# Moving the one-hot compare of the scatter steps through a two-bank PSUM buffer

A Trainium2 kernel in raw Bass, reviewed for correctness before it was run.

## The reference

~~~python
import numpy as np
import jax
import jax.numpy as jnp
def _softmax(x, axis=-1):
    return jax.nn.softmax(x, axis=axis)
def _gelu(x):
    return jax.nn.gelu(x, approximate=True)
def _silu(x):
    return jax.nn.silu(x)
def _sigmoid(x):
    return jax.nn.sigmoid(x)
def _layernorm(x, axis=-1, eps=1e-05):
    m = jnp.mean(x, axis=axis, keepdims=True)
    v = jnp.var(x, axis=axis, keepdims=True)
    return (x - m) / jnp.sqrt(v + eps)
def _scatter_add(tgt, idx, src, axis=0):
    return tgt.at[idx].add(src)
def _segment_sum(src, seg, n):
    return jax.ops.segment_sum(src, seg, n)
kernel_name = 'mk_gnn_resnorm_d1_gnn_r8_859a8e'
def setup_inputs(seed: int=0):
    np.random.seed(seed)
    _w = jnp.asarray
    def _rec_inputs():
        import jax
        import jax.numpy as jnp
        _gk = jax.random.key(seed)
        x = -0.0003713 + 1 * jax.random.normal(jax.random.fold_in(_gk, 1), (12500, 128), jnp.float32)
        src = jax.random.randint(jax.random.fold_in(_gk, 2), (200000,), 0, 12500, jnp.int32)
        dst = jax.random.randint(jax.random.fold_in(_gk, 3), (200000,), 0, 12500, jnp.int32)
        _o = jnp.argsort(dst, stable=True)
        src = src[_o]
        dst = dst[_o]
        edge_type_8 = jax.random.randint(jax.random.fold_in(_gk, 12), (200000,), 0, 8, jnp.int32)
        return (x, src, dst, edge_type_8)
    x, src, dst, edge_type_8 = _rec_inputs()
    def _L0_gnn_setup():
        import jax, jax.numpy as jnp
        import numpy as np
        N_NODES = 12500
        N_EDGES = 200000
        HIDDEN = 128
        N_REL = 8
        N_BASES = 8
        N_LAYERS = 2
        def _rgcn_conv(x, src, dst, et, basis, comp, root, bias):
            W = jnp.einsum('rb,bio->rio', comp, basis)
            xw = jnp.einsum('ni,rio->nro', x, W)
            msgs = xw[src, et]
            seg = dst * N_REL + et
            summed = jax.ops.segment_sum(msgs, seg, num_segments=N_NODES * N_REL)
            cnt = jax.ops.segment_sum(jnp.ones((msgs.shape[0],), x.dtype), seg, num_segments=N_NODES * N_REL)
            mean = summed / jnp.maximum(cnt, 1.0)[:, None]
            agg = mean.reshape(N_NODES, N_REL, HIDDEN).sum(axis=1)
            return agg + x @ root + bias
        key = jax.random.key(seed)
        ks = jax.random.split(key, 8)
        x = jax.random.normal(ks[0], (N_NODES, HIDDEN), dtype=jnp.float32)
        edge_index = jax.random.randint(ks[1], (2, N_EDGES), 0, N_NODES, dtype=jnp.int64)
        edge_type = jax.random.randint(ks[2], (N_EDGES,), 0, N_REL, dtype=jnp.int64)
        s = 1.0 / np.sqrt(HIDDEN)
        basis = jax.random.normal(ks[3], (N_LAYERS, N_BASES, HIDDEN, HIDDEN), dtype=jnp.float32) * s
        comp = jax.random.normal(ks[4], (N_LAYERS, N_REL, N_BASES), dtype=jnp.float32) * (1.0 / np.sqrt(N_BASES))
        root = jax.random.normal(ks[5], (N_LAYERS, HIDDEN, HIDDEN), dtype=jnp.float32) * s
        bias = jnp.zeros((N_LAYERS, HIDDEN), dtype=jnp.float32)
        return {'x': x, 'edge_index': edge_index, 'edge_type': edge_type, 'basis': basis, 'comp': comp, 'root': root, 'bias': bias}
    _L0_gnn_all = _L0_gnn_setup()
    _L0_gnn_in = {k: v for k, v in _L0_gnn_all.items() if k in ('basis', 'comp', 'root', 'bias')}
    del _L0_gnn_all
    return {'x': x, 'src': src, 'dst': dst, 'edge_type_8': edge_type_8, 'L0_gnn_basis': _L0_gnn_in['basis'], 'L0_gnn_comp': _L0_gnn_in['comp'], 'L0_gnn_root': _L0_gnn_in['root'], 'L0_gnn_bias': _L0_gnn_in['bias']}
def reference(x, src, dst, edge_type_8, L0_gnn_basis, L0_gnn_comp, L0_gnn_root, L0_gnn_bias):
    import jax
    import jax.numpy as jnp
    def _L0_gnn_ref(x, edge_index, edge_type, basis, comp, root, bias):
        import jax, jax.numpy as jnp
        import numpy as np
        N_NODES = 12500
        N_EDGES = 200000
        HIDDEN = 128
        N_REL = 8
        N_BASES = 8
        N_LAYERS = 2
        def _rgcn_conv(x, src, dst, et, basis, comp, root, bias):
            W = jnp.einsum('rb,bio->rio', comp, basis)
            xw = jnp.einsum('ni,rio->nro', x, W)
            msgs = xw[src, et]
            seg = dst * N_REL + et
            summed = jax.ops.segment_sum(msgs, seg, num_segments=N_NODES * N_REL)
            cnt = jax.ops.segment_sum(jnp.ones((msgs.shape[0],), x.dtype), seg, num_segments=N_NODES * N_REL)
            mean = summed / jnp.maximum(cnt, 1.0)[:, None]
            agg = mean.reshape(N_NODES, N_REL, HIDDEN).sum(axis=1)
            return agg + x @ root + bias
        src, dst = (edge_index[0], edge_index[1])
        h = x
        for l in range(N_LAYERS):
            h_new = _rgcn_conv(h, src, dst, edge_type, basis[l], comp[l], root[l], bias[l])
            h_new = jax.nn.relu(h_new)
            h = h_new + h
        return h
    edge_index = jnp.stack([src, dst])
    x = _layernorm(x + _L0_gnn_ref(x, edge_index, edge_type_8, L0_gnn_basis, L0_gnn_comp, L0_gnn_root, L0_gnn_bias), axis=-1)
    return x
_drawn_inputs = setup_inputs
def setup_inputs(seed=0):
    import zlib
    import numpy as np
    out = dict(_drawn_inputs(seed))
    spreads = {'L0_gnn_bias': (0.0, 0.1)}
    factors = {}
    for name, (base, spread) in spreads.items():
        noise = np.random.default_rng([zlib.crc32(name.encode()), seed]).standard_normal(out[name].shape)
        drawn = base * np.exp(spread * noise) if base else spread * noise
        out[name] = jnp.asarray(drawn.astype(out[name].dtype))
    for name, factor in factors.items():
        out[name] = (out[name] * factor).astype(out[name].dtype)
    return out
~~~

## The kernel before

This version passed the check below.

Parts that the change does not touch are left out, as marked.

~~~python
import numpy as np
import concourse.bass as bass
from concourse import mybir
from concourse.alu_op_type import AluOpType as ALU
from contextlib import ExitStack
F32 = mybir.dt.float32
I32 = mybir.dt.int32
BF16 = mybir.dt.bfloat16
ACT = mybir.ActivationFunctionType
P = 128
EPS = 1e-5
COUNT_BITS = 4095
TRUE_BY_SCHEDULE = "the schedule on the chip takes them from counts of tiles and windows, bounded by the shapes"
def build(nc, x, srcT, src_tail, etT, et_tail, dst_ends, dst, et, basis, comp, root, bias, out):
    N, H = x.shape
    E = dst.shape[0]
    LAYERS, RELS, BASES = comp.shape
    R = 128
    TILES = -(-E // R)
    FULL = E // R
    TAIL = E - FULL * R
    assert TAIL
    PACK = 5
    PACK_EDGES = PACK * R
    PACKS = -(-TILES // PACK)
    FULL_PACKS = E // PACK_EDGES
    assert FULL_PACKS == PACKS - 1
    PAD = PACKS * PACK_EDGES - E
    WIN = P
    WINDOWS = -(-N // WIN)
    TURN = 8
    TURNS = -(-(PACKS + WINDOWS - 1) // TURN)
    STEPS = TURNS * TURN
    GROUPS = -(-STEPS // P)
    RING = 100
    HALF = RING // 2
    FLIGHT = 20
    GROUP = 10
    LAG = RING - FLIGHT
    IN_RING = RING // PACK
    assert RING % PACK == 0
    ROUNDS = TILES // RING
    REST = TILES - ROUNDS * RING
    assert REST and ROUNDS >= 4 and HALF % GROUP == 0 and GROUP % PACK == 0
    ROWS = 125
    COLS = E // ROWS
    assert ROWS * COLS == E
    TROWS = -(-PACKS // P)
    TLAST = PACKS - (TROWS - 1) * P
    CH = 512
    CHUNKS = -(-N // CH)
    SPAN = 2
    assert SPAN * P >= P + WINDOWS
    BIG = 100000.0
    assert max(PACKS, STEPS + 1) <= COUNT_BITS
    NODE_TILES = -(-N // P)
    STAGES = 6
    HOTS = 4
    assert TURN % HOTS == 0
    def width(c):
        return min(CH, N - c * CH)
    def parts(c):
        return [(k, min(P, width(c) - k)) for k in range(0, width(c), P)]
    def pieces(c):
        whole = width(c) // P * P
        return [q for q in ((0, P, whole), (whole, width(c) - whole, H)) if q[1] and q[2]]
    keys = nc.dram_tensor("keys", (PACKS, PACK_EDGES), F32).ap()
    counts = nc.dram_tensor("counts", (PACKS, PACK_EDGES), F32).ap()
    products = [nc.dram_tensor(f"products{n}", (N * RELS, H), F32).ap() for n in range(LAYERS)]
    idxT = nc.dram_tensor("idxT", (R, TILES), I32).ap()
    step_pack = nc.dram_tensor("step_pack", (GROUPS * P, 2), I32).ap()
    step_col = nc.dram_tensor("step_col", (GROUPS * P, 1), I32).ap()
    pack_step = nc.dram_tensor("pack_step", (TROWS * P, 1), I32).ap()
    with ExitStack() as ctx:
        def sb(name, shape, dt=F32):
            return ctx.enter_context(nc.sbuf_tensor(name, shape, dt))
        def sem(name):
            return ctx.enter_context(nc.semaphore(name))
        hT = sb("hT", [P, N])
        aggT = sb("aggT", [P, (WINDOWS + 1) * WIN])
        ring = sb("ring", [P, RING * P])
        relnorm = sb("relnorm", [P, 2, PACK, STEPS])
        W = sb("W", [P, LAYERS, RELS * H])
        onehot = sb("onehot", [P, HOTS * PACK, P])
        S = sb("S", [P, 2, 8 * P])
        rows = sb("rows", [P, HOTS * PACK, P])
        misc = rows
        idx_rest = sb("idx_rest", [P, REST], I32)
        iota = misc[:, 0:SPAN, :].rearrange("p k c -> p (k c)")
        seg_order = sb("seg_order", [P, P])
        ident = sb("ident", [P, P])
        ones = misc[:, SPAN, :]
        compB = misc[:, SPAN + 1, 0:LAYERS * RELS * BASES]
        part = sb("part", [P, 1])
        step_no = sb("step_no", [P, GROUPS])
        tile_base = sb("tile_base", [P, TROWS])
        rootW = sb("rootW", [P, LAYERS, H])
        biasT = sb("biasT", [P, LAYERS])
        idx = sb("idx", [P, 2, HALF], I32)
        sched_i = sb("sched_i", [TROWS, P], I32)
        before = sb("before", [TROWS, TROWS])
        carry = sb("carry", [TROWS, 1])
        offT = sb("offT", [P, TROWS])
        one_dd = sb("one_dd", [P, TROWS, 3], BF16)
        dd = sb("dd", [P, TROWS])
        found = sb("found", [P, GROUPS, 3])
        tmpg = sb("tmpg", [P, 3, GROUPS])
        win128 = sb("win128", [P, GROUPS])
        idxg = sb("idxg", [P, GROUPS], I32)
        stile = sb("stile", [P, GROUPS, 2], I32)
        scol = sb("scol", [P, GROUPS], I32)
        first_last = sb("first_last", [P, 4])
        ends = misc[:, SPAN + 2, 0:2 * RELS]
        bounds = misc[:, SPAN + 2, 2 * RELS:6 * RELS]
        init = misc[:, SPAN + 2, 6 * RELS:8 * RELS]
        NB = 8
        stats = W[:, 0, 0:NB * 24].rearrange("p (q i k) -> p q i k", q=NB, k=6)
        moments = W[:, 0, NB * 24:NB * 32].rearrange("p (q i k) -> p q i k", q=NB, k=2)
        rstd = W[:, 0, NB * 32:NB * 44].rearrange("p (q k i) -> p q k i", q=NB, k=3)
        epsc = sb("epsc", [P, 1])
        bank = [ctx.enter_context(nc.psum_tensor(f"bank{i}", [P, 512], F32)) for i in range(8)]
        carry_psum, turned_psum = bank[3][0:TROWS, 256:257], bank[3][:, 264:264 + 2 * TROWS]
        seg_psum = bank[7][:, 0:P]
        a = 0
        def carve(n):
            nonlocal a
            v = aggT[0:ROWS, a:a + n]
            a += n
            return v
        dst_f = carve(COLS + 2)
        et_f = carve(COLS)
        keep = carve(COLS + 1)
        mine = carve(COLS)
        pair_f = aggT[0:ROWS, N - 2 * COLS:N]
        dst_i, et_i = dst_f.bitcast(I32), et_f.bitcast(I32)
        total = dst_f[:, 0:COLS]
        key, count = pair_f[:, 0:COLS], pair_f[:, COLS:2 * COLS]
        tile_nodes = aggT[0:TROWS, a:a + 2 * P].bitcast(I32).rearrange("p (k j) -> p k j", k=2)
        tile_win = aggT[0:TROWS, a + 2 * P:a + 4 * P].rearrange("p (k j) -> p k j", k=2)
        sched = aggT[0:TROWS, a + 4 * P:a + 8 * P].rearrange("p (k j) -> p k j", k=4)
        assert a + 8 * P <= N - 2 * COLS
        spare = relnorm[:, :, :, :].rearrange("p t k s -> p (t k s)")
        stage = ring[:, 0:STAGES * RELS * H].rearrange("p (s c) -> p s c", s=STAGES)
        at = STAGES * RELS * H
        mask = ring[:, at:at + TROWS * SPAN * P // 2].bitcast(BF16).rearrange("p (b s) -> p b s", b=TROWS)
        at += TROWS * SPAN * P // 2
        ones_bf = ring[:, at:at + P // 2].bitcast(BF16)
        at += P // 2
        src_all = ring[:, at:at + TILES].bitcast(I32)
        et_all = ring[:, at + TILES:at + 2 * TILES].bitcast(I32)
        assert at + 2 * TILES <= RING * P
        diag = spare[:, 0:8 * P].rearrange("p (k c) -> p k c", c=P)
        at = 8 * P
        boundT = spare[0:RELS, at:at + 4 * P].rearrange("p (k c) -> p k c", k=4)
        runT = spare[0:RELS, at + 4 * P:at + 8 * P].rearrange("p (k c) -> p k c", k=4)
        assert at + 8 * P <= 2 * PACK * STEPS
        basis_sb = onehot[:, 0:LAYERS * BASES, :].rearrange("p (l b) o -> p l b o", l=LAYERS)
        x_in = S[:, :, :].rearrange("p a (b c) -> p (a b) c", b=2)
        rows_out = x_in
        pair_in = aggT[:, 0:GROUPS * 2 * PACK_EDGES].rearrange("p (b t s) -> p b t s", b=GROUPS, t=2)
        assert GROUPS * 2 * PACK_EDGES <= N - 2 * COLS
        assert 2 * PAD == PACK * P
        pad_row = misc[0:1, SPAN + 3:SPAN + 8, :].rearrange("a k c -> a (k c)").rearrange("a (h c) -> a h c", h=2)
        final_x = onehot[:, 0:16, :].rearrange("p (a b) o -> p a (b o)", a=4)
        iota_done, const_done = sem("iota_done"), sem("const_done")
        cleared = sem("cleared")
        tiles_in, edges_in, weights_in, rest_in = sem("tiles_in"), sem("edges_in"), sem("weights_in"), sem("rest_in")
        comp_in, basis_in = sem("comp_in"), sem("basis_in")
        x_loaded = [sem(f"x_loaded{k}") for k in range(4)]
        x_turned, x_kept = sem("x_turned"), sem("x_kept")
        diag_made, diag_used, w_summed, w_kept = sem("diag_made"), sem("diag_used"), sem("w_summed"), sem("w_kept")
        dve_step = sem("dve_step")
        to_pe, from_pe = sem("sched_to_pe"), sem("sched_from_pe")
        mask_made, mask_used = sem("mask_made"), sem("mask_used")
        sched_ready, tables_out = sem("sched_ready"), sem("tables_out")
        bounds_to_pe, bounds_from_pe, init_kept = sem("bounds_to_pe"), sem("bounds_from_pe"), sem("init_kept")
        pairs_ready, pairs_out = sem("pairs_ready"), sem("pairs_out")
        pair_got = [sem(f"pair_got{k}") for k in range(2)]
        turned_in, idx_made, idx_out = sem("turned_in"), sem("idx_made"), sem("idx_out")
        rel_made, table_turned, table_kept = sem("rel_made"), sem("table_turned"), sem("table_kept")
        v_made, ln_ready, ln_done = sem("v_made"), sem("ln_ready"), sem("ln_done")
        var_ready, std_ready = sem("var_ready"), sem("std_ready")
        x_again = [sem(f"x_again{k}") for k in range(4)]
        out_done = [sem(f"out_done{k}") for k in range(4)]
        class Layer:
            def __init__(self, n):
                self.n = n
                self.got = [sem(f"got{k}_{n}") for k in range(FLIGHT // GROUP)]
                self.idx_in = [sem(f"idx_in{k}_{n}") for k in range(2)]
                self.landed = sem(f"landed_{n}")
                self.multiplied, self.staged = sem(f"multiplied_{n}"), sem(f"staged_{n}")
                self.stored = [sem(f"stored{k}_{n}") for k in range(STAGES)]
                self.root_made = sem(f"root_made_{n}")
                self.agg_ready = sem(f"agg_ready_{n}")
                self.onehots = sem(f"onehots_{n}")
                self.matched = sem(f"matched_{n}")
                self.taken = sem(f"taken_{n}")
                self.scattered = sem(f"scattered_{n}")
                self.added = sem(f"added_{n}")
                self.relu_made = sem(f"relu_made_{n}")
                self.made, self.made_pool = sem(f"made_{n}"), sem(f"made_pool_{n}")
        layers = [Layer(n) for n in range(LAYERS)]
        def move_rows(eng, dram, sbuf, c, to_dram, done):
            whole = width(c) // P * P
            for lo, n, w in ((0, P, whole), (whole, width(c) - whole, width(c) - whole)):
                if w:
                    d = dram[c * CH + lo:c * CH + lo + w, :].rearrange("(t p) f -> p t f", p=n)
                    s = sbuf[0:n, lo:lo + w // n * H].rearrange("p (t f) -> p t f", f=H)
                    eng.dma_start(*((d, s) if to_dram else (s, d))).then_inc(done, 16)
        def store_rows(eng, dram, sbuf, c, done):
            move_rows(eng, dram, sbuf, c, True, done)
        def moves(c):
            return (width(c) >= P) + (width(c) % P > 0)
        def stores(k, upto=CHUNKS):
            return sum(moves(c) for c in range(k, upto, 4))
        def over_turns(eng, body):
            body(0)
            with eng.Fori(1, TURNS) as i:
                body(i)
        def by_pool(L, c):
            return L.n == 1 and c % 2 == 1
        def nodes(c):
            return slice(c * CH, c * CH + width(c))
        def wait_made(eng, L, c):
            pool = sum(by_pool(L, k) for k in range(c + 1))
            if pool:
                eng.wait_ge(L.made_pool, pool)
            eng.wait_ge(L.made, c + 1 - pool)
        def tile_nodes_of(i):
            return slice(i * P, min(N, i * P + P))
        def stored_count(q):
            return len(range(q, NODE_TILES, STAGES))
        def tiles_of(c):
            return range(c * (CH // P), min(NODE_TILES, (c + 1) * (CH // P)))
        def steps_of(g):
            return min(P, STEPS - g * P)
        table_parts = [(g, half, lo, hi) for g in range(GROUPS) for half in range(2) for lo, hi in ((0, 3), (3, PACK))]
        T_BANKS = ((4, 5, 6, 7), (0, 1, 2, 3, 4, 5))
        LEAD = 8
        PER_CHUNK = RELS * BASES // LEAD
        def variance(dve, v, c, link):
# ... lines 242 to 247 left out
            for i, (k, n) in enumerate(parts(c)):
                ins = v.bn_stats(stats[0:n, q, i, :], bank[q][0:n, k:k + H])
            link(ins)
            for i, (k, n) in enumerate(parts(c)):
                ins = v.bn_aggr(moments[0:n, q, i, :], stats[0:n, q, i, :])
            ins.then_inc(var_ready, 1)
        def factors(dve, v, c, link):
# ... lines 255 to 258 left out
            v.scalar_tensor_tensor(rstd[:, q, 2, 0:m], moments[:, q, 0:m, 0], -1.0, rstd[:, q, 1, 0:m],
                                   ALU.mult, ALU.mult).then_inc(ln_ready, 1)
        block = ctx.enter_context(nc.Block())
        @block.gpsimd
        def _(pool):
# ... lines 264 to 279 left out
            pool.wait_ge(pairs_ready, 1)
            for half, (of_packs, of_edges) in enumerate(((keys, key), (counts, count))):
                flat = of_packs.rearrange("t k -> (t k)")
                g.dma_start(flat[0:E].rearrange("(p c) -> p c", p=ROWS), of_edges).then_inc(pairs_out, 16)
                g.dma_start(flat[E:].rearrange("(a c) -> a c", a=1), pad_row[:, half, :]).then_inc(pairs_out, 16)
            pool.wait_ge(pairs_out, 64)
            for k in range(GROUPS):
                if k >= 2:
                    pool.wait_ge(pair_got[k % 2], 32 * (k // 2))
                for half, of_packs in enumerate((keys, counts)):
                    g.indirect_dma_start(out=pair_in[:, k, half], out_offset=None, in_=of_packs,
                                         in_offset=bass.IndirectOffsetOnAxis(ap=idxg[:, k:k + 1], axis=0)
# ... lines 292 to 321 left out
            L = layers[1]
# ... lines 323 to 419 left out
        def _(act):
            s = nc.scalar
            act.dma_start(compB[:], comp.rearrange("l r b -> (l r b)").rearrange("(a n) -> a n", a=1)
                          .to_broadcast([P, LAYERS * RELS * BASES])).then_inc(comp_in, 16)
            for c in range(4):
                move_rows(act, x, x_in[:, c], c, False, x_loaded[c])
# ... lines 426 to 432 left out
            def keep_w(q):
                act.wait_ge(w_summed, q + 1)
                s.activation(W[:, q // 2, q % 2 * 512:(q % 2 + 1) * 512], bank[4 + q % 2][:], ACT.Copy).then_inc(w_kept, 1)
            def keep_x(c):
                act.wait_ge(x_turned, c + 1)
                s.activation(hT[:, c * CH:c * CH + width(c)], bank[c % 2][:, 0:width(c)], ACT.Copy).then_inc(x_kept, 1)
                if c + 4 < CHUNKS:
                    move_rows(act, x, x_in[:, c % 4], c + 4, False, x_loaded[c % 4])
            def keep_product(L, i):
# ... lines 442 to 444 left out
                for half in range(2):
                    j = 2 * i + half
                    act.wait_ge(L.multiplied, j + 1)
                    s.activation(stage[0:n, i % STAGES, half * 512:(half + 1) * 512],
                                 bank[T_BANKS[L.n][j % len(T_BANKS[L.n])]][0:n, :], ACT.Copy).then_inc(L.staged, 1)
            def start_agg(L, c):
                act.wait_ge(L.root_made, c + 1)
                s.activation(aggT[:, c * CH:c * CH + width(c)], bank[c % 2][:, 0:width(c)], ACT.Identity,
                             bias=biasT[:, L.n:L.n + 1]).then_inc(L.agg_ready, 1)
            for c in range(LEAD):
# ... lines 455 to 470 left out
            for q, (g, half, lo, hi) in enumerate(table_parts):
                act.wait_ge(table_turned, q + 1)
                m = steps_of(g)
                s.activation(relnorm[0:R, half, lo:hi, g * P:g * P + m],
                             bank[6 + q % 2][0:R, 0:(hi - lo) * P].rearrange("p (k s) -> p k s", s=P)[:, :, 0:m],
                             ACT.Copy).then_inc(table_kept, 1)
            for c in range(CHUNKS):
# ... lines 478 to 509 left out
            def normalise(c):
# ... lines 511 to 514 left out
                for i, (k, n) in enumerate(parts(c)):
                    last = s.activation(rows_out[0:n, o, k:k + H], bank[q][0:n, k:k + H], ACT.Identity,
                                        bias=rstd[0:n, q, 2, i:i + 1], scale=rstd[0:n, q, 1, i:i + 1])
                last.then_inc(ln_done, 1)
# ... lines 519 to 524 left out
        def _(pe):
            t = nc.tensor
            pe.wait_ge(const_done, 1)
            def turn_x(c):
# ... lines 529 to 531 left out
                for k, n in parts(c):
                    last = t.transpose(bank[c % 2][:, k:k + n], x_in[0:n, c % 4, k:k + H], ident[0:n, 0:n])
                last.then_inc(x_turned, 1)
            def w_product(n):
# ... lines 536 to 540 left out
                if n % 32 == 0 and q >= 2:
                    pe.wait_ge(w_kept, q - 1)
                t.matmul(bank[4 + q % 2][:, r % 4 * H:(r % 4 + 1) * H], diag[:, n % 8], basis_sb[:, l, b, :],
                         start=(b == 0), stop=(b == BASES - 1)).then_inc(diag_used, 1)
                if n % 32 == 31:
                    pe.wait_ge(diag_used, n + 1)
                    pe.sem_inc(w_summed, 1)
            def multiply(L, i):
                w, banks = tile_nodes_of(i), T_BANKS[L.n]
                for half in range(2):
                    j = 2 * i + half
                    if j >= len(banks):
                        pe.wait_ge(L.staged, j - len(banks) + 1)
                    t.matmul(bank[banks[j % len(banks)]][0:w.stop - w.start, :], hT[:, w],
                             W[:, L.n, half * 512:(half + 1) * 512], start=True, stop=True).then_inc(L.multiplied, 1)
            def root_product(L, c):
                if c >= 2:
                    pe.wait_ge(L.agg_ready, c - 1)
                t.matmul(bank[c % 2][:, 0:width(c)], rootW[:, L.n, :], hT[:, c * CH:c * CH + width(c)],
                         start=True, stop=True).then_inc(L.root_made, 1)
            def turn_bounds():
                pe.wait_ge(bounds_to_pe, 1)
                for k in range(4):
                    last = t.transpose(bank[2][0:RELS, k * P:k * P + ROWS], bounds[0:ROWS, k * RELS:(k + 1) * RELS],
                                       ident[0:ROWS, 0:ROWS])
                last.then_inc(bounds_from_pe, 1)
# ... lines 567 to 569 left out
            def turn_runs():
                pe.wait_ge(bounds_to_pe, 2)
                for k in range(2):
                    last = t.transpose(bank[2][0:ROWS, k * RELS:(k + 1) * RELS], runT[:, k, 0:ROWS], ident[0:RELS, 0:RELS])
                last.then_inc(bounds_from_pe, 1)
            def turn_schedule():
# ... lines 576 to 578 left out
            def count_masks():
                pe.wait_ge(mask_made, TROWS)
                for k in range(GROUPS):
                    for i in range(min(k + 1, TROWS)):
                        m = mask[:, i, (k - i) * P:(k - i + 1) * P] if k - i < SPAN else ones_bf
                        last = t.matmul(bank[3][:, 3 * k:3 * k + 3], m, one_dd[:, i, :], start=(i == 0),
                                        stop=(i == min(k, TROWS - 1)))
                last.then_inc(mask_used, 1)
# ... lines 587 to 613 left out
            L = layers[0]
# ... lines 615 to 617 left out
            for q, (g, half, lo, hi) in enumerate(table_parts):
# ... lines 619 to 621 left out
                for k in range(lo, hi):
                    last = t.transpose(bank[6 + q % 2][0:R, (k - lo) * P:(k - lo + 1) * P],
                                       pair_in[:, g, half, k * R:(k + 1) * R], ident[:])
                last.then_inc(table_turned, 1)
            for c in range(CHUNKS):
                root_product(L, c)
            def scatter(L, i):
                for u in range(TURN):
                    pe.wait_ge(L.onehots, i * TURN + u + 1)
                    pe.wait_ge(L.taken, i * TURN + u + 1)
                    for k in range(PACK):
                        at = u % HOTS * PACK + k
                        last = t.matmul(bank[u % HOTS][:, 0:P], rows[0:R, at, :], onehot[0:R, at, :],
                                        start=(k == 0), stop=(k == PACK - 1))
                    last.then_inc(L.scattered, 1)
# ... lines 637 to 647 left out
            for c in range(CHUNKS):
# ... lines 649 to 652 left out
                for k, n in parts(c):
                    t.matmul(bank[c % NB][0:n, k:k + H], hT[:, c * CH + k:c * CH + k + n], ident[:], start=True, stop=False)
                    last = t.matmul(bank[c % NB][0:n, k:k + H], ident[0:n, 0:n], final_x[0:n, c % 4, k:k + H],
                                    start=False, stop=True)
                last.then_inc(v_made, 1)
        @block.vector
        def _(dve):
# ... lines 660 to 663 left out
                ins.then_inc(dve_step, 1)
                dve.wait_ge(dve_step, chain[0])
            v.memset(src_all[:, FULL:TILES], 0)
            link(v.memset(et_all[:, FULL:TILES], 0))
            dve.sem_inc(cleared, 1)
            v.memset(tile_nodes, 0)
            v.memset(dst_i[:, 0:1], N + 1)
            link(v.memset(dst_i[:, COLS + 1:COLS + 2], N + 1))
            dve.sem_inc(cleared, 1)
            v.memset(pad_row[:, 0, :], -1.0)
            v.memset(pad_row[:, 1, :], 0.0)
            v.memset(epsc[:], EPS)
            v.memset(aggT[:, N:], 0.0)
            v.memset(runT, 0.0)
            dve.wait_ge(iota_done, 1)
            v.tensor_scalar(ident[:], iota[:, 0:P], part[:], None, ALU.is_equal)
            link(v.tensor_scalar(before[:], iota[0:TROWS, 0:TROWS], part[0:TROWS], None, ALU.is_gt))
            dve.sem_inc(const_done, 1)
            dve.wait_ge(turned_in, 64)
            link(v.scalar_tensor_tensor(src_all, src_all, float(RELS), et_all, ALU.mult, ALU.add))
            dve.sem_inc(idx_made, 1)
            dve.wait_ge(edges_in, 64)
            v.tensor_tensor(keep, dst_i[:, 1:COLS + 2], dst_i[:, 0:COLS + 1], ALU.is_equal)
            v.tensor_scalar(first_last[0:ROWS, 0:1], dst_i[:, 1:2], float(RELS), None, ALU.mult)
            v.tensor_scalar(first_last[0:ROWS, 1:2], dst_i[:, COLS:COLS + 1], float(RELS), None, ALU.mult)
            link(v.scalar_tensor_tensor(key, dst_i[:, 1:COLS + 1], float(RELS), et_i, ALU.mult, ALU.add))
            v.tensor_scalar(ends[0:ROWS, 0:RELS], iota[0:ROWS, 0:RELS], first_last[0:ROWS, 0:1], None, ALU.add)
            link(v.tensor_scalar(ends[0:ROWS, RELS:], iota[0:ROWS, 0:RELS], first_last[0:ROWS, 1:2], None, ALU.add))
            for r in range(2 * RELS):
                link(v.tensor_scalar(mine, key, ends[0:ROWS, r:r + 1], 0.0, ALU.is_equal, ALU.add,
                                     accum_out=bounds[0:ROWS, r:r + 1]))
            link(v.tensor_tensor(first_last[0:ROWS, 2:3], first_last[0:ROWS, 0:1], first_last[0:ROWS, 1:2], ALU.is_equal))
            v.tensor_scalar(bounds[0:ROWS, 2 * RELS:3 * RELS], ones[0:ROWS, 0:RELS], first_last[0:ROWS, 2:3], keep[:, 0:1],
                            ALU.mult, ALU.mult)
            link(v.tensor_scalar(bounds[0:ROWS, 3 * RELS:], ones[0:ROWS, 0:RELS], first_last[0:ROWS, 2:3],
                                 keep[:, COLS:COLS + 1], ALU.mult, ALU.mult))
            dve.sem_inc(bounds_to_pe, 1)
            link(v.tensor_copy(key, dst_i[:, 1:COLS + 1]))
            dve.wait_ge(tiles_in, 6 * 16)
            link(v.tensor_scalar(tile_nodes, tile_nodes, WIN.bit_length() - 1, None, ALU.logical_shift_right))
            link(v.tensor_copy(tile_win, tile_nodes))
            link(v.memset(tile_win[0:1, 1, 0:1], -1.0))
            link(v.scalar_tensor_tensor(sched[:, 0, :], tile_win[:, 0, :], -1.0, tile_win[:, 1, :], ALU.add, ALU.subtract))
            link(v.tensor_tensor_scan(sched[:, 1, :], ones[0:TROWS, :], sched[:, 0, :], 0.0, ALU.mult, ALU.add))
            dve.sem_inc(to_pe, 1)
            dve.wait_ge(bounds_from_pe, 1)
            link(v.tensor_copy(boundT[:, :, 0:ROWS], bank[2][0:RELS, :].rearrange("p (k c) -> p k c", k=4)[:, :, 0:ROWS]))
            v.tensor_tensor_scan(runT[:, 2, 0:ROWS], boundT[:, 2, 0:ROWS], boundT[:, 1, 0:ROWS], 0.0, ALU.mult, ALU.add)
            link(v.tensor_tensor_scan(runT[:, 3, 0:ROWS][:, ::-1], boundT[:, 3, 0:ROWS][:, ::-1],
                                      boundT[:, 0, 0:ROWS][:, ::-1], 0.0, ALU.mult, ALU.add))
            v.tensor_copy(runT[:, 0, 1:ROWS], runT[:, 2, 0:ROWS - 1])
            link(v.tensor_tensor(runT[:, 1, 0:ROWS - 1], runT[:, 2, 0:ROWS - 1], runT[:, 3, 1:ROWS], ALU.add))
            dve.sem_inc(bounds_to_pe, 1)
            dve.wait_ge(from_pe, 1)
            link(v.tensor_copy(carry[:], carry_psum))
            link(v.tensor_scalar(sched[:, 3, :], sched[:, 1, :], carry[:], None, ALU.add))
            link(v.tensor_tensor(sched[:, 2, :], tile_win[:, 0, :], sched[:, 3, :], ALU.subtract))
            link(v.tensor_copy(sched_i[:], sched[:, 2, :]))
            dve.sem_inc(to_pe, 1)
            dve.wait_ge(bounds_from_pe, 2)
            link(v.tensor_copy(init[0:ROWS, :], bank[2][0:ROWS, 0:2 * RELS]))
            dve.wait_ge(from_pe, 2)
            v.tensor_scalar(tmpg[:, 0, 0:1], part[:], float(TLAST), BIG, ALU.is_ge, ALU.mult)
            v.memset(one_dd[:, :, 0], 1.0)
            v.tensor_copy(ones_bf, ones[:])
            v.tensor_copy(dd[:], turned_psum[:, TROWS:2 * TROWS])
            link(v.tensor_copy(one_dd[:, :, 1], turned_psum[:, TROWS:2 * TROWS]))
            v.tensor_tensor(one_dd[:, :, 2], dd[:], one_dd[:, :, 1], ALU.subtract)
            link(v.tensor_tensor(offT[:], turned_psum[:, 0:TROWS], tile_base[:], ALU.subtract))
            link(v.tensor_tensor(offT[:, TROWS - 1:TROWS], offT[:, TROWS - 1:TROWS], tmpg[:, 0, 0:1], ALU.add))
            for i in range(TROWS):
                w = min(SPAN, GROUPS - i) * P
                v.tensor_scalar(mask[:, i, 0:w], iota[:, 0:w], offT[:, i:i + 1], None, ALU.is_ge).then_inc(mask_made, 1)
            def count_pairs(r):
                link(v.tensor_scalar(mine, et_i, float(r), None, ALU.is_equal))
                link(v.tensor_tensor_scan(total, keep[:, 0:COLS], mine, init[0:ROWS, r:r + 1], ALU.mult, ALU.add))
                link(v.tensor_tensor_scan(total[:, ::-1], keep[:, 1:COLS + 1][:, ::-1], total[:, ::-1],
                                          init[0:ROWS, RELS + r:RELS + r + 1], ALU.mult, ALU.max))
                link(v.copy_predicated(count, mine.bitcast(mybir.dt.uint32), total))
            count_pairs(0)
            dve.wait_ge(mask_used, 1)
            link(v.tensor_copy(found[:], bank[3][:, 0:3 * GROUPS].rearrange("p (g c) -> p g c", c=3)))
            tile1 = found[:, :, 0]
            link(v.tensor_tensor(tmpg[:, 2, :], found[:, :, 1], found[:, :, 2], ALU.add))
            link(v.tensor_tensor(tmpg[:, 0, :], tmpg[:, 2, :], step_no[:], ALU.add))
            v.tensor_scalar(win128[:], tmpg[:, 0, :], float(P), None, ALU.mult)
            v.tensor_scalar(scol[:], tmpg[:, 0, :], float(WINDOWS), float(WIN), ALU.min, ALU.mult)
            v.tensor_scalar(idxg[:], tile1, -1.0, None, ALU.add)
            v.tensor_copy(stile[:, :, 0], tile1)
            link(v.tensor_scalar(tmpg[:, 1, :], tile1, -1.0, None, ALU.add))
            for k in range(1, PACKS // IN_RING + 1):
                link(v.tensor_scalar(tmpg[:, 2, :], tile1, float(k * IN_RING + 1), float(IN_RING), ALU.is_ge, ALU.mult))
                link(v.tensor_tensor(tmpg[:, 1, :], tmpg[:, 1, :], tmpg[:, 2, :], ALU.subtract))
            link(v.tensor_scalar(stile[:, :, 1], tmpg[:, 1, :], float(PACK * P), None, ALU.mult))
            dve.sem_inc(sched_ready, 1)
            for r in range(1, RELS):
                count_pairs(r)
            dve.sem_inc(pairs_ready, 1)
            for k in range(GROUPS):
                dve.wait_ge(pair_got[k % 2], 32 * (k // 2 + 1))
                v.tensor_scalar(pair_in[:, k, 0], pair_in[:, k, 0], win128[:, k:k + 1], None, ALU.subtract)
                link(v.tensor_scalar(pair_in[:, k, 1], pair_in[:, k, 1], 1.0, None, ALU.max))
                v.reciprocal(pair_in[:, k, 1], pair_in[:, k, 1]).then_inc(rel_made, 1)
            dve.wait_ge(table_kept, len(table_parts))
            dve.wait_ge(tables_out, 48)
            dve.wait_ge(w_kept, 2 * LAYERS)
            link(v.tensor_copy(seg_psum, seg_order[:]))
            for L in layers:
                dve.sem_inc(L.scattered, 1)
                dve.sem_inc(L.added, 2)
            def match(L, i, u):
                hot = onehot[0:R, u % HOTS * PACK:(u % HOTS + 1) * PACK, :]
                of_turn = relnorm[0:R, :, :, bass.ds(i * TURN, TURN)]
                keys = of_turn[:, 0, :, u:u + 1].to_broadcast([R, PACK, P])
                weights = of_turn[:, 1, :, u:u + 1].to_broadcast([R, PACK, P])
                v.tensor_tensor(hot, seg_psum[0:R].unsqueeze(1).to_broadcast([R, PACK, P]), keys,
                                ALU.is_equal).then_inc(L.matched, 1)
                dve.wait_ge(L.matched, i * TURN + u + 1)
                v.tensor_tensor(hot, hot, weights, ALU.mult).then_inc(L.onehots, 1)
            def add_step(L, at, u, col):
                dve.wait_ge(L.scattered, at + 1)
                dve.wait_ge(L.added, at + 1)
                to = aggT[:, bass.ds(col, WIN)]
                v.tensor_tensor(to, to, bank[u % HOTS][:, 0:P], ALU.add).then_inc(L.added, 1)
            def columns(first, n):
                _, cols = nc.values_load_multi_w_load_instructions(
                    step_col[bass.ds(first, n), :].rearrange("s a -> a s"), engines=[mybir.EngineType.DVE],
                    min_val=0, max_val=WINDOWS * WIN, skip_runtime_bounds_check_because=TRUE_BY_SCHEDULE)
                return cols
            for L in layers:
                def body(i):
                    first = isinstance(i, int) and i == 0
                    if first:
                        match(L, i, 0)
                        dve.wait_ge(L.agg_ready, CHUNKS)
                        cols = columns(0, TURN - 1)
                    else:
                        cols = columns(i * TURN - 1, TURN)
                    for u in range(first, TURN):
                        match(L, i, u)
                        add_step(L, i * TURN + u, (u - 1) % HOTS, cols[u - first])
                over_turns(dve, body)
                add_step(L, STEPS, (TURN - 1) % HOTS, columns(STEPS - 1, 1)[0])
                dve.wait_ge(L.added, STEPS + 2)
                for c in range(CHUNKS + 4):
                    if c < CHUNKS and not by_pool(L, c):
                        w = nodes(c)
                        v.scalar_tensor_tensor(hT[:, w], aggT[:, w], 0.0, hT[:, w], ALU.max, ALU.add).then_inc(L.made, 1)
                    if L.n == 1 and 2 <= c < CHUNKS + 2:
                        variance(dve, v, c - 2, link)
                    if L.n == 1 and c >= 4:
                        factors(dve, v, c - 4, link)
def kernel(x, src, dst, edge_type_8, L0_gnn_basis, L0_gnn_comp, L0_gnn_root, L0_gnn_bias):
    import concourse.bacc as bacc
    from concourse.bass_utils import run_bass_kernel_spmd
    src, dst, et = np.asarray(src), np.asarray(dst), np.asarray(edge_type_8)
    rows = 128
    full = src.shape[0] // rows * rows
    pack = 5 * rows
    packed = dst.shape[0] // pack * pack
    arrays = {
        "x": np.asarray(x),
        "srcT": np.ascontiguousarray(src[:full].reshape(-1, rows).T),
        "src_tail": np.ascontiguousarray(src[full:]),
        "etT": np.ascontiguousarray(et[:full].reshape(-1, rows).T),
        "et_tail": np.ascontiguousarray(et[full:]),
        "dst_ends": np.ascontiguousarray(dst[:packed].reshape(-1, pack)[:, [0, -1]].T),
        "dst": dst, "et": et,
        "basis": np.asarray(L0_gnn_basis), "comp": np.asarray(L0_gnn_comp),
        "root": np.asarray(L0_gnn_root), "bias": np.asarray(L0_gnn_bias),
    }
    arrays = {k: np.ascontiguousarray(a) for k, a in arrays.items()}
    nc = bacc.Bacc("TRN2", target_bir_lowering=False, num_devices=1)
    args = [nc.dram_tensor(k, a.shape, mybir.dt.from_np(a.dtype), kind="ExternalInput").ap() for k, a in arrays.items()]
    out = nc.dram_tensor("out", arrays["x"].shape, F32, kind="ExternalOutput").ap()
    build(nc, *args, out)
    r = run_bass_kernel_spmd(nc, [arrays], core_ids=[0])
    return r.results[0]["out"]
~~~

## The change

Each scatter step builds five one-hot blocks on VectorE: a compare of `seg_psum` against the keys, then a multiply by the weights. The change sends the compare's result to a two-bank PSUM tensor, `hot_psum`, instead of writing `onehot` in SBUF and reading it back in place. The multiply then takes its first input from PSUM and writes the finished blocks to `onehot` for TensorE. Banks 4 and 5 become one tensor, `wide`, so that 640 contiguous columns fit, and the `bank` list keeps its eight entries for all other users.

~~~diff
--- before.py
+++ after.py
@@ -117,9 +117,13 @@
         stats = W[:, 0, 0:NB * 24].rearrange("p (q i k) -> p q i k", q=NB, k=6)
         moments = W[:, 0, NB * 24:NB * 32].rearrange("p (q i k) -> p q i k", q=NB, k=2)
         rstd = W[:, 0, NB * 32:NB * 44].rearrange("p (q k i) -> p q k i", q=NB, k=3)
         epsc = sb("epsc", [P, 1])
-        bank = [ctx.enter_context(nc.psum_tensor(f"bank{i}", [P, 512], F32)) for i in range(8)]
+        bank = [ctx.enter_context(nc.psum_tensor(f"bank{i}", [P, 512], F32)) for i in range(4)]
+        wide = ctx.enter_context(nc.psum_tensor("wide", [P, 2, 512], F32))
+        bank += [wide[:, k, :] for k in range(2)]
+        bank += [ctx.enter_context(nc.psum_tensor(f"bank{i}", [P, 512], F32)) for i in range(6, 8)]
+        hot_psum = wide[:, :, :].rearrange("p b c -> p (b c)")[:, 0:PACK * P].rearrange("p (k c) -> p k c", k=PACK)
         carry_psum, turned_psum = bank[3][0:TROWS, 256:257], bank[3][:, 264:264 + 2 * TROWS]
         seg_psum = bank[7][:, 0:P]
         a = 0
         def carve(n):
@@ -775,12 +779,12 @@
                 hot = onehot[0:R, u % HOTS * PACK:(u % HOTS + 1) * PACK, :]
                 of_turn = relnorm[0:R, :, :, bass.ds(i * TURN, TURN)]
                 keys = of_turn[:, 0, :, u:u + 1].to_broadcast([R, PACK, P])
                 weights = of_turn[:, 1, :, u:u + 1].to_broadcast([R, PACK, P])
-                v.tensor_tensor(hot, seg_psum[0:R].unsqueeze(1).to_broadcast([R, PACK, P]), keys,
+                v.tensor_tensor(hot_psum, seg_psum[0:R].unsqueeze(1).to_broadcast([R, PACK, P]), keys,
                                 ALU.is_equal).then_inc(L.matched, 1)
                 dve.wait_ge(L.matched, i * TURN + u + 1)
-                v.tensor_tensor(hot, hot, weights, ALU.mult).then_inc(L.onehots, 1)
+                v.tensor_tensor(hot, hot_psum, weights, ALU.mult).then_inc(L.onehots, 1)
             def add_step(L, at, u, col):
                 dve.wait_ge(L.scattered, at + 1)
                 dve.wait_ge(L.added, at + 1)
                 to = aggT[:, bass.ds(col, WIN)]
~~~

## The check

The check is the build for the chip, then a run in the instruction-level simulator with its race detector on. The run must end, and the outputs must be finite and agree with the reference within bounds. The ways it can end:

A. it passes
B. a data race: two accesses to the same memory (SBUF, PSUM or DRAM) that nothing orders, a PSUM bank conflict among them
C. a semaphore race: a wait that different increments can meet, or an increment or clear that is not ordered with a wait and can change what the wait sees
D. deadlock or hang: instructions wait on each other for ever, whether the build finds the cycle, the simulator stops, or the run times out
E. NaN or inf turns up in an output or on the way
F. wrong values: finite, but they differ from the reference by more than the check allows
G. a read of memory that was never written or still holds another tile's data, or an access out of bounds
H. the build refuses the kernel: no space, an operand or instruction that the hardware rules do not allow, or a check of the builder such as low-precision accumulation
I. the chip stops the program with an error

## The review, before the run

**Allocation and shapes.** There are four single banks, a `[P, 2, 512]` tensor and two more banks, which makes eight. `bank[4]` and `bank[5]` are now slices of `wide`, and every use shown only slices them further. `hot_psum` is columns 0 to 639: all of bank 4 and 128 columns of bank 5. Both are fp32, so the PSUM write rule holds. Each `tensor_tensor` has exactly one PSUM input (`seg_psum`, then `hot_psum`), within the Trainium skill's PSUM limit of one for VectorE. A VectorE output that spans two banks is new in this kernel and carries a small build risk.

**Read after write inside `match`.** `dve.wait_ge(L.matched, i * TURN + u + 1)` stands between the compare and the multiply. Safe.

**Reuse of `hot_psum` by the next step.** The next compare overwrites what the previous multiply read. Both run in order on VectorE, with `add_step` between them. No semaphore covers exactly this pair, but it is a write after an earlier read on one in-order queue. A small doubt.

**`onehot` slots.** The multiply writes slot `u % HOTS`. Earlier `add_step` calls have waited on `L.scattered` past that slot's last matmul, as before. Safe.

**Banks 4 and 5 in layer 0.** The W products and the layer 0 products (`T_BANKS[0] = (4, 5, 6, 7)`) precede the tables on TensorE and ScalarE. VectorE waits for `table_kept` and `w_kept` before its first match. The existing write of `seg_psum` in bank 7 relies on the same order. During the steps TensorE uses `bank[u % HOTS]`, banks 0 to 3. Safe.

**Banks 4 and 5 at the end.** The final matmuls into `bank[c % NB]` need the layer 1 `made` counts, which follow all matches. Safe.

**Banks 4 and 5 at the start of layer 1.** This place deserves the least trust. `T_BANKS[1] = (0, 1, 2, 3, 4, 5)`, so the layer 1 products rotate through both halves of `wide`. ScalarE drains them in `keep_product`.

On VectorE, layer 0 ends with 25 `scalar_tensor_tensor` writes of `hT`, each incrementing `L.made`. The loop then enters layer 1, where `body(0)` does this:

`match(L, i, 0)`
`dve.wait_ge(L.agg_ready, CHUNKS)`

The match comes before the wait and contains no wait on TensorE or ScalarE. Formerly it wrote only SBUF, and its `onehot` slot was already free, so running early was harmless. Now its compare writes banks 4 and 5 without a wait.

There are 98 node tiles and two halves each, so j runs from 0 to 195. Chunk 23 holds tiles 92 to 95, j = 184 to 191. Of these, j = 184 and 190 land in bank 4, and 185 and 191 in bank 5. They use the `hT` chunk that VectorE makes just before its last chunk. VectorE then goes straight to the match, and no edge leads from those matmuls or their ScalarE reads to the compare.

The timing also overlaps. VectorE needs roughly 0.6 µs per chunk, about 15 µs for 25 chunks. ScalarE must evacuate 196 half-tiles of 512 columns at more than 0.5 µs each, about 100 µs. The match therefore falls in the middle of the products. VectorE writes, TensorE writes and ScalarE reads all meet in the same banks.

The result is a PSUM race. The compare can destroy a product before ScalarE copies it, and a product can replace the one-hot before the multiply reads it. Numbers would be wrong as well, but the race detector should speak first.

**Semaphore counts.** `matched`, `onehots`, `scattered` and `added` keep their increments and waits, so no new hang or semaphore race appears.

A repair is to wait for the layer's products to be drained before the first match, for instance by moving the `agg_ready` wait above it if ScalarE drains the products first. Another is to keep the layer 1 products off banks 4 and 5.

Chances: A 4%, B 87%, C 1%, D 1%, E 1%, F 2%, G 1%, H 3%, I 0%.

Forecast: B

## The result

The version failed with a data race.

~~~text
RaceCondition: Single-core race (core 0)
WRITE(wide) without proper synchronization with prior op READ(wide) which is DVE instruction #151, but this WRITE is only synchronized with DVE instructions through #150.
Prior Instruction I-7351 : DVE TensorTensor wait:S[matched_0]>=1 out=[dt.float32@onehot_set:[[2560, 128], [1, 640]]] in=[dt.float32@wide_set:[[1024, 128], [1, 640]], dt.float32@relnorm_set+2080:[[4160, 128], [416, 5], [0, 128]]] op=AluOpType.mult  update:S[onehots_0]++1
Current Instruction I-7368 : DVE TensorTensor out=[dt.float32@wide_set:[[1024, 128], [1, 640]]] in=[dt.float32@bank7_set:[[512, 128], [0, 5], [1, 128]], dt.float32@relnorm_set+1:[[4160, 128], [416, 5], [0, 128]]] op=AluOpType.is_equal  update:S[matched_0]++1
~~~

## The repair

A later version passed the same check. Against the failing version:

~~~diff
--- before.py
+++ after.py
@@ -625,19 +625,19 @@
                     pe.wait_ge(table_kept, q - 1)
                 for k in range(lo, hi):
                     last = t.transpose(bank[6 + q % 2][0:R, (k - lo) * P:(k - lo + 1) * P],
                                        pair_in[:, g, half, k * R:(k + 1) * R], ident[:])
                 last.then_inc(table_turned, 1)
             for c in range(CHUNKS):
                 root_product(L, c)
             def scatter(L, i):
                 for u in range(TURN):
-                    pe.wait_ge(L.onehots, i * TURN + u + 1)
+                    pe.wait_ge(L.onehots, i * TURN + u + 2)
                     pe.wait_ge(L.taken, i * TURN + u + 1)
                     for k in range(PACK):
                         at = u % HOTS * PACK + k
                         last = t.matmul(bank[u % HOTS][:, 0:P], rows[0:R, at, :], onehot[0:R, at, :],
                                         start=(k == 0), stop=(k == PACK - 1))
                     last.then_inc(L.scattered, 1)
             for L in layers:
                 if L.n == 1:
                     for i in range(NODE_TILES):
@@ -769,41 +769,44 @@
                 link(v.tensor_scalar(pair_in[:, k, 1], pair_in[:, k, 1], 1.0, None, ALU.max))
                 v.reciprocal(pair_in[:, k, 1], pair_in[:, k, 1]).then_inc(rel_made, 1)
             dve.wait_ge(table_kept, len(table_parts))
             dve.wait_ge(tables_out, 48)
             dve.wait_ge(w_kept, 2 * LAYERS)
             link(v.tensor_copy(seg_psum, seg_order[:]))
             for L in layers:
                 dve.sem_inc(L.scattered, 1)
                 dve.sem_inc(L.added, 2)
+                dve.sem_inc(L.onehots, 1)
             def match(L, i, u):
                 hot = onehot[0:R, u % HOTS * PACK:(u % HOTS + 1) * PACK, :]
                 of_turn = relnorm[0:R, :, :, bass.ds(i * TURN, TURN)]
                 keys = of_turn[:, 0, :, u:u + 1].to_broadcast([R, PACK, P])
                 weights = of_turn[:, 1, :, u:u + 1].to_broadcast([R, PACK, P])
+                dve.wait_ge(L.onehots, i * TURN + u + 1)
                 v.tensor_tensor(hot_psum, seg_psum[0:R].unsqueeze(1).to_broadcast([R, PACK, P]), keys,
                                 ALU.is_equal).then_inc(L.matched, 1)
                 dve.wait_ge(L.matched, i * TURN + u + 1)
                 v.tensor_tensor(hot, hot_psum, weights, ALU.mult).then_inc(L.onehots, 1)
             def add_step(L, at, u, col):
                 dve.wait_ge(L.scattered, at + 1)
                 dve.wait_ge(L.added, at + 1)
                 to = aggT[:, bass.ds(col, WIN)]
                 v.tensor_tensor(to, to, bank[u % HOTS][:, 0:P], ALU.add).then_inc(L.added, 1)
             def columns(first, n):
                 _, cols = nc.values_load_multi_w_load_instructions(
                     step_col[bass.ds(first, n), :].rearrange("s a -> a s"), engines=[mybir.EngineType.DVE],
                     min_val=0, max_val=WINDOWS * WIN, skip_runtime_bounds_check_because=TRUE_BY_SCHEDULE)
                 return cols
             for L in layers:
                 def body(i):
                     first = isinstance(i, int) and i == 0
                     if first:
+                        dve.wait_ge(L.staged, 2 * NODE_TILES)
                         match(L, i, 0)
                         dve.wait_ge(L.agg_ready, CHUNKS)
                         cols = columns(0, TURN - 1)
                     else:
                         cols = columns(i * TURN - 1, TURN)
                     for u in range(first, TURN):
                         match(L, i, u)
                         add_step(L, i * TURN + u, (u - 1) % HOTS, cols[u - first])
                 over_turns(dve, body)
~~~

## Which parts matter

Each of these was run through the same check:

- only the part of the repair at lines 778 to 778 (from `def match(L, i, u):`) of the failing version: read memory that it had not written, or went out of bounds ("RuntimeError: Attempt to read data for sbuf tensor onehot (id: 11) accessed memory that's uninitialized")
- only the part of the repair at lines 783 to 783 (from `v.tensor_tensor(hot_psum, seg_psum[0:R].unsqueeze(1).to_broadcast([R, `) of the failing version: deadlocked ("DeadlockException: Deadlock detected! / simulate(): machine quiescent with 7 timeline(s) still parked — deadlock: /   core 0 I-2128: parked on SemWait { wait: SyncWait { sync_type: semaphore, id: 169, ant_name: Some("taken_0"), wait_mode: sem_ge_reg, wait_value: None, wait_reg: Some("SP_tmp_2125") }, receive_overhead_ns: 0 }")
- the repair without its part at lines 634 to 634 (from `pe.wait_ge(L.onehots, i * TURN + u + 1)`) of the failing version: read memory that it had not written, or went out of bounds ("RuntimeError: Attempt to read data for sbuf tensor onehot (id: 11) accessed memory that's uninitialized")
- the repair without its part at lines 778 to 778 (from `def match(L, i, u):`) of the failing version: deadlocked ("DeadlockException: Deadlock detected! / simulate(): machine quiescent with 7 timeline(s) still parked — deadlock: /   core 0 I-2128: parked on SemWait { wait: SyncWait { sync_type: semaphore, id: 169, ant_name: Some("taken_0"), wait_mode: sem_ge_reg, wait_value: None, wait_reg: Some("SP_tmp_2125") }, receive_overhead_ns: 0 }")
- the repair without its part at lines 801 to 801 (from `match(L, i, 0)`) of the failing version: failed with a data race ("PsumBankConflict: PSUM bank conflict (core 0): DVE WRITE(wide) and the earlier PE WRITE(wide) both use PSUM bank 4, partitions 0-31, and nothing orders them: the earlier instruction is PE instruction #2596 and engine DVE is only synchronized with PE instructions through #2585. Two engines may not access one 2048-byte PSUM bank within the same 32-partition quadrant at the same time, reads included and whether or not their bytes overlap (here partitions 0-127 on PE and 0-127 on DVE): the bank is one single-ported RAM per partition and the hardware does not")
- only the part of the repair at lines 634 to 634 (from `pe.wait_ge(L.onehots, i * TURN + u + 1)`) of the failing version: failed with a data race, as before

## Why

**The fault.** Before the change, `match` built its five blocks in `hot`, the slot `u % HOTS` of `onehot`. The next step's compare wrote another slot, and a slot came round again four steps later. After the change every step's compare writes the same buffer, `hot_psum`, and every multiply reads it. The reuse distance fell from four steps to one, and no wait was added for it.

**The two instructions in the message.** The prior one is a multiply: it waits for `matched_0` at 1 and reads `relnorm` at offset 2080. STEPS is 416 and PACK is 5, so 2080 is the start of the weights half, and the step is `u = 0`. The current one is a compare that reads `relnorm` at offset 1, the keys of `u = 1`. Both belong to `body(0)` of layer 0.

Between them stand `dve.wait_ge(L.agg_ready, CHUNKS)` and the loads in `columns`. The range starts at 1, so `match(L, 0, 1)` comes before the first `add_step`. The last wait concerning VectorE's own work is the multiply's wait on `matched`, which covers the first compare. VectorE is therefore known to be done through #150, while the read of `wide` is #151. The checker does not take issue order on VectorE as completion of an earlier compute instruction.

Later pairs are no better covered. `add_step` at step u waits for `scattered` at u + 1, which is one preset plus scatters 0 to u − 1. Scatter u − 1 waited for `onehots` at u, which means multiplies 0 to u − 1. Multiply u, the one just issued, is still open when compare u + 1 comes.

**What removes it.** The wait `dve.wait_ge(L.onehots, i * TURN + u + 1)` before the compare, with `dve.sem_inc(L.onehots, 1)` as a preset, means that multiplies 0 to u − 1 have finished. The changed PE wait, `i * TURN + u + 2`, makes up for the preset. The three belong together, as the runs show:

- The wait without the preset deadlocks. At step 0 the wait stands ahead of the multiply that would raise `onehots` first, on the same engine, so VectorE waits for its own later instruction. The printed line shows only one of the seven parked timelines, on `taken_0`.
- The preset without the shifted PE wait lets TensorE read `onehot` before the multiply has written it, hence the uninitialised read.
- The shifted PE wait alone leaves the race as it was.

This is a cure: it adds the missing edge.

**A second fault.** `dve.wait_ge(L.staged, 2 * NODE_TILES)` does not touch the reported race. Without it the rest of the repair fails with `PsumBankConflict` on bank 4, a VectorE write of `wide` against an earlier TensorE write. `T_BANKS[1]` rotates layer 1's products through banks 4 and 5, and the first `match` stood ahead of any wait on them. Waiting for all 196 `staged` increments means that ScalarE has copied every product out, so this also cures.

**Not settled.** The conflict message does not name the layer; the code points to layer 1. The `staged` wait alone was not run. A smaller form for the first race would keep the old counts and wait for `onehots` at `i * TURN + u`, skipped at the very first step (not run). The runs do not show why the preset alone reports the uninitialised read ahead of the race.

## On a chip

The second fault can do harm: the Trainium skill's page "PSUM — Partial Sum Buffer" says two engines on one bank and quadrant at once raise `PSUM_COLLISION`, with wrong reads and mostly dropped writes. For the reported race, a VectorE write after a VectorE read, nothing shown settles whether a chip would give wrong values: the unordered same-engine hazard between two instructions on the same data that the page "VectorE: DVE Perf Modes" reports as measured is a read after a write.

## The review in hindsight

The letter was right, but the place that failed first was dismissed. The step was: "No semaphore covers exactly this pair, but it is a write after an earlier read on one in-order queue. A small doubt." It assumed that issue order is enough for the detector. The kernel argued otherwise: `match` itself waits on `matched` between two VectorE instructions, there for a read after a write, and `link` waits on `dve_step` after its instruction.

The words "with `add_step` between them" are also wrong for the first pair, since `body(0)` runs `match(L, i, 0)` and then enters the loop with `match(L, i, 1)`. For later pairs, counting `scattered` back to `onehots` would have shown that `add_step` covers the multiplies only up to the one before the last.

The place named as least trusted, layer 1's products in banks 4 and 5, is a real second fault. The repair without its `staged` wait fails with a conflict on bank 4, which fits it. The two fixes proposed were for that place alone. They add no wait between multiply 0 and compare 1, so the reported race would have stayed (not run).

## What to carry to other kernels

When a change moves a temporary from a rotating set of slots into one shared buffer, count the reuse distance again and find the wait that covers the last reader, even when reader and next writer are on one engine. This check does not accept program order on VectorE as that wait. When a scratch buffer is laid over PSUM banks that other phases use, look at the first use in each phase, including instructions issued ahead of that phase's waits. When a semaphore is preset, recount every wait on it together with the preset: in the runs above, the preset without the shifted wait gave an early read, and the new wait without the preset a deadlock.
